# A change to a kernel

A Trainium2 kernel in raw Bass for eight cores. Each change is traced through the code before it is run; then its result is given, and at the end why.

## The reference

~~~python
import numpy as np
import jax
import jax.numpy as jnp
def _softmax(x, axis=-1):
    return jax.nn.softmax(x, axis=axis)
def _gelu(x):
    return jax.nn.gelu(x, approximate=True)
def _silu(x):
    return jax.nn.silu(x)
def _sigmoid(x):
    return jax.nn.sigmoid(x)
def _layernorm(x, axis=-1, eps=1e-05):
    m = jnp.mean(x, axis=axis, keepdims=True)
    v = jnp.var(x, axis=axis, keepdims=True)
    return (x - m) / jnp.sqrt(v + eps)
def _scatter_add(tgt, idx, src, axis=0):
    return tgt.at[idx].add(src)
def _segment_sum(src, seg, n):
    return jax.ops.segment_sum(src, seg, n)
kernel_name = 'mk_seq_preln_d1_jaxref_r4_5c32e5'
def setup_inputs(seed: int=0):
    np.random.seed(seed)
    _w = jnp.asarray
    def _L0_attn_setup():
        import jax, jax.numpy as jnp
        import numpy as np
        B, T, D, C = (4, 2048, 256, 64)
        key = jax.random.key(seed)
        k1, k2, k3 = jax.random.split(key, 3)
        out = jax.random.normal(k1, (B, T, D), jnp.float32)
        W_write = jax.random.normal(k2, (D, D), jnp.float32) / np.float32(np.sqrt(D))
        W_read = jax.random.normal(k3, (D, D), jnp.float32) / np.float32(np.sqrt(D))
        decay = jnp.float32(4.6)
        log_alpha = jnp.log(jnp.float32(0.03))
        return {'out': out, 'W_write': W_write, 'W_read': W_read, 'decay': decay, 'log_alpha': log_alpha}
    _L0_attn_in = _L0_attn_setup()
    def _L0_ffn_setup():
        import jax, jax.numpy as jnp
        import numpy as np
        HID = 256
        INTER = 1024
        RDIM = 128
        HEADS = 4
        NUM_EXPERTS = 4096
        NUM_KEYS = 128
        TOPK = 8
        B, T = (2, 512)
        key = jax.random.key(seed)
        ks = jax.random.split(key, 8)
        s = lambda fan_in: 1.0 / np.sqrt(fan_in)
        return {'hidden_states': jax.random.normal(ks[0], (B, T, HID), jnp.float32), 'Wq': jax.random.normal(ks[1], (HEADS * RDIM, HID), jnp.float32) * s(HID), 'keys': jax.random.normal(ks[2], (HEADS, NUM_KEYS, 2, RDIM // 2), jnp.float32) * s(RDIM // 2), 'down_embed': jax.random.normal(ks[3], (NUM_EXPERTS, HID), jnp.float32) * 0.02, 'up_embed': jax.random.normal(ks[4], (NUM_EXPERTS, HID), jnp.float32) * 0.02, 'Wg': jax.random.normal(ks[5], (INTER, HID), jnp.float32) * s(HID), 'Wu': jax.random.normal(ks[6], (INTER, HID), jnp.float32) * s(HID), 'Wd': jax.random.normal(ks[7], (HID, INTER), jnp.float32) * s(INTER)}
    _L0_ffn_in = _L0_ffn_setup()
    _d = {'L0_attn_out': _L0_attn_in['out'], 'L0_attn_W_write': _L0_attn_in['W_write'], 'L0_attn_W_read': _L0_attn_in['W_read'], 'L0_attn_decay': _L0_attn_in['decay'], 'L0_attn_log_alpha': _L0_attn_in['log_alpha'], 'L0_ffn_Wq': _L0_ffn_in['Wq'], 'L0_ffn_keys': _L0_ffn_in['keys'], 'L0_ffn_down_embed': _L0_ffn_in['down_embed'], 'L0_ffn_up_embed': _L0_ffn_in['up_embed'], 'L0_ffn_Wg': _L0_ffn_in['Wg'], 'L0_ffn_Wu': _L0_ffn_in['Wu'], 'L0_ffn_Wd': _L0_ffn_in['Wd']}
    _x0 = _d['L0_attn_out']
    _d['L0_attn_out'] = jax.random.normal(jax.random.fold_in(jax.random.key(seed), 1), (8, 512, 256), dtype=_x0.dtype)
    del _x0
    return _d
def reference(L0_attn_out, L0_attn_W_write, L0_attn_W_read, L0_attn_decay, L0_attn_log_alpha, L0_ffn_Wq, L0_ffn_keys, L0_ffn_down_embed, L0_ffn_up_embed, L0_ffn_Wg, L0_ffn_Wu, L0_ffn_Wd):
    def _L0_attn_ref(out, W_write, W_read, decay, log_alpha):
        import jax, jax.numpy as jnp
        import numpy as np
        B, T, D, C = (4, 2048, 256, 64)
        Bd, Td, Dd = out.shape
        nC = Td // C
        out32 = out.astype(jnp.float32)
        gamma = jax.nn.sigmoid(decay)
        log_gamma = jnp.log(gamma)
        v = out32 @ W_write.T
        wk = jnp.pad(out32[:, :-1], ((0, 0), (1, 0), (0, 0)))
        rk = out32
        p = jnp.arange(C)
        diffs = jnp.maximum(p[:, None] - 1 - p[None, :], 0)
        causal = (p[:, None] > p[None, :]).astype(jnp.float32)
        M = jnp.exp(diffs * log_gamma) * causal
        dec_inter = gamma ** p
        gw = gamma ** (C - 1 - p)
        gC = gamma ** C
        def chunk(x):
            return x.reshape(Bd, nC, C, Dd).transpose(1, 0, 2, 3)
        rk_c, wk_c, v_c = (chunk(rk), chunk(wk), chunk(v))
        def body(W, xs):
            r, w, vv = xs
            inter = jnp.einsum('bde,bce->bcd', W, r) * dec_inter[None, :, None]
            S = jnp.einsum('bcd,bed->bce', r, w)
            intra = jnp.einsum('bce,bed->bcd', S * M, vv)
            W_new = gC * W + jnp.einsum('bcd,bce->bde', vv * gw[None, :, None], w)
            return (W_new, inter + intra)
        W0 = jnp.zeros((Bd, Dd, Dd), jnp.float32)
        _, reads = jax.lax.scan(body, W0, (rk_c, wk_c, v_c))
        reads = reads.transpose(1, 0, 2, 3).reshape(Bd, Td, Dd)
        alpha = jnp.exp(log_alpha)
        return out + alpha * (reads @ W_read.T).astype(out.dtype)
    def _L0_ffn_ref(hidden_states, Wq, keys, down_embed, up_embed, Wg, Wu, Wd):
        import jax, jax.numpy as jnp
        import numpy as np
        HID = 256
        INTER = 1024
        RDIM = 128
        HEADS = 4
        NUM_EXPERTS = 4096
        NUM_KEYS = 128
        TOPK = 8
        B, T = (2, 512)
        b, t, _ = hidden_states.shape
        q = hidden_states @ Wq.T
        q = q.reshape(b, t, 2, HEADS, RDIM // 2)
        q = jnp.transpose(q, (2, 0, 1, 3, 4))
        sim = jnp.einsum('pbthn,hkpn->pbthk', q, keys)
        sx, ix = jax.lax.top_k(sim[0], TOPK)
        sy, iy = jax.lax.top_k(sim[1], TOPK)
        all_scores = (sx[..., :, None] + sy[..., None, :]).reshape(b, t, HEADS, TOPK * TOPK)
        all_indices = (ix[..., :, None] * NUM_KEYS + iy[..., None, :]).reshape(b, t, HEADS, TOPK * TOPK)
        scores, pk = jax.lax.top_k(all_scores, TOPK)
        indices = jnp.take_along_axis(all_indices, pk, axis=-1)
        down = down_embed[indices]
        up = up_embed[indices]
        w = jnp.einsum('btd,bthkd->bthk', hidden_states, down)
        w = jax.nn.silu(w) * jax.nn.softmax(scores, axis=-1)
        experts_states = jnp.einsum('bthk,bthkd->btd', w, up)
        mlp = jax.nn.silu(hidden_states @ Wg.T) * (hidden_states @ Wu.T) @ Wd.T
        return mlp + experts_states
    x = L0_attn_out
    x = x + _L0_attn_ref(_layernorm(x, axis=-1), L0_attn_W_write, L0_attn_W_read, L0_attn_decay, L0_attn_log_alpha)
    x = x + _L0_ffn_ref(_layernorm(x, axis=-1), L0_ffn_Wq, L0_ffn_keys, L0_ffn_down_embed, L0_ffn_up_embed, L0_ffn_Wg, L0_ffn_Wu, L0_ffn_Wd)
    return x
_drawn_inputs = setup_inputs
def setup_inputs(seed=0):
    import zlib
    import numpy as np
    out = dict(_drawn_inputs(seed))
    spreads = {}
    factors = {'L0_ffn_Wq': 8.0, 'L0_ffn_keys': 8.0, 'L0_ffn_down_embed': 8.0, 'L0_ffn_up_embed': 8.0}
    for name, (base, spread) in spreads.items():
        noise = np.random.default_rng([zlib.crc32(name.encode()), seed]).standard_normal(out[name].shape)
        drawn = base * np.exp(spread * noise) if base else spread * noise
        out[name] = jnp.asarray(drawn.astype(out[name].dtype))
    for name, factor in factors.items():
        out[name] = (out[name] * factor).astype(out[name].dtype)
    return out
~~~

## The kernel

This version passes the check below. Parts that the changes do not touch are left out, as marked.

~~~python
from contextlib import ExitStack
import concourse.bass as bass
from concourse import mybir
ALU = mybir.AluOpType
ACT = mybir.ActivationFunctionType
F32, F16, BF16, I32, U32 = mybir.dt.float32, mybir.dt.float16, mybir.dt.bfloat16, mybir.dt.int32, mybir.dt.uint32
AX_X = mybir.AxisListType.X
NCORES = 8
P = 128
T, D = 512, 256
NQ = T // P
KC = D // P
INTER = 1024
NIC = INTER // P
HEADS, NK, TOPK, HALF = 4, 128, 8, 64
PICKS = HEADS * TOPK
NE = 4096
NI = NE // P
EPS = 1e-5
X_SCALE = 2.0 ** 10
W_SCALE = 2.0 ** 14
P_SCALE = 2.0 ** 12
HALVES = ((0, 0), (0, 1), (1, 0))
EXPONENT = 0x7F800000
PIECE = 1024
NPIECE = 2 * KC * NE // PIECE
NDOWN = NPIECE // 2
BLOCKS = NI // NDOWN
NCHUNK = 4
CHUNK = P // NCHUNK
BUILD = CHUNK // 2
QUARTER = CHUNK // 4
LANES = 4
A_LANES = 2
PER_GROUP = 2 * BUILD * NI
ROW_WORDS = NQ * PER_GROUP // 2
NQUARTER = P // QUARTER
def dense_kernel(nc, x, wwrite, wreadT, scalars, wq, keys, down, up, wg, wu, wd,
                 ident_d, diffs_d, causal_d, iota_d, rank_d, out):
    ctx = ExitStack()
    with ctx:
        def sbuf(name, cols, dt=F32):
            return ctx.enter_context(nc.sbuf_tensor(name, [P, cols], dt))
        sems = {}
        def sem(name):
            if name not in sems:
                sems[name] = ctx.enter_context(nc.semaphore(name))
            return sems[name]
        class Region:
            def __init__(self, whole, start=0):
                self.whole, self.at = whole, start
            def take(self, n, dt=F32):
                words = n if dt in (F32, I32, U32) else n // 2
                v = self.whole[:, self.at:self.at + words]
                self.at += words
                assert self.at <= self.whole.shape[1], self.at
                return v if dt == F32 else v.bitcast(dt)
        embs = sbuf("embs", NPIECE * PIECE)
        raw_emb = embs[:, :]
        parts = embs[:, :].bitcast(F16).rearrange("p (m s c) -> p m s c", m=NPIECE, s=2)
        def down_w(s, k, i):
            at = k * BLOCKS * P + (i % BLOCKS) * P
            return parts[:, i // BLOCKS, s, at:at + P]
        def up_piece(s, m):
            if s == 1:
                return parts[:, NDOWN + m, 0]
            if m < 2:
                return homes[:, m]
            return parts[:, NDOWN + m - 2, 1]
        def up_w(s, i):
            at = (i % BLOCKS) * D
            return up_piece(s, i // BLOCKS)[:, at:at + D]
        a = Region(embs, NDOWN * PIECE)
        xin = a.take(NQ * D).rearrange("p (q d) -> p q d", q=NQ)
# ... lines 75 to 87 left out
        BLOCKS_RAW, BLOCKS_MLP = s.at // T, 20
        e = Region(zone, s.at)
        wq_sb = e.take(4 * D).rearrange("p (g d) -> p g d", g=4)
        keys_sb = e.take(4 * NK).rearrange("p (g k) -> p g k", g=4)
# ... lines 92 to 107 left out
        def a_rows(n, part, g):
            whole = a_sb[:, n].rearrange("p u (s b i r) -> p u s b i r", s=2, b=BUILD // A_LANES, r=A_LANES)
            return whole[:, :, part, g // A_LANES, :, g % A_LANES]
        def b_rows(n, g):
            return b_sb[:, n].rearrange("p (b j r) -> p b j r", b=BUILD // LANES, r=LANES)[:, g // LANES, :, g % LANES]
# ... lines 113 to 119 left out
        P_LATE = s.at
        p_late = [s.take(NI // 2 * QUARTER * NQ).rearrange("p (i t) -> p i t", i=NI // 2) for _ in range(4)]
        NSCALED = 3
        scaled_sb = sbuf("scaled", NSCALED * PIECE)
        scaled = scaled_sb[:, :].rearrange("p (n c) -> p n c", c=PIECE)
        homes = scaled[:, 2].bitcast(F16).rearrange("p (n c) -> p n c", n=2)
        squared = [scaled[:, n].bitcast(BF16) for n in (0, 1, 0, 1, 2, 2, 2)]
        squared += [late[:, P_LATE + n * PIECE:P_LATE + (n + 1) * PIECE].bitcast(BF16) for n in (0, 1, 0)]
        small = sbuf("small", 6104)
        s = Region(small)
        x2s = s.take(2 * KC * T, F16).rearrange("p (s k t) -> p s k t", s=2, k=KC)
        x1 = s.take(NQ * D).rearrange("p (q d) -> p q d", q=NQ)
        p_late += [x1[:, 2 * n:2 * n + 2].rearrange("p q d -> p (q d)").rearrange("p (i t) -> p i t", i=NI // 2) for n in range(2)]
        hit_p = small[:, s.at:s.at + PER_GROUP].bitcast(F16).rearrange("p (n s b i r) -> p n s b i r", n=2, s=2, b=BUILD // A_LANES, r=A_LANES)
        top = s.take(2 * NQ * HEADS * TOPK).rearrange("p (g q h k) -> p g q h k", g=2, q=NQ, h=HEADS)
        topi = s.take(2 * NQ * HEADS * TOPK, U32).rearrange("p (g q h k) -> p g q h k", g=2, q=NQ, h=HEADS)
        comb = s.take(HEADS * 64).rearrange("p (h a b) -> p h a b", h=HEADS, a=TOPK)
        best = s.take(NQ * PICKS).rearrange("p (q h k) -> p q h k", q=NQ, h=HEADS)
        besti = s.take(NQ * PICKS, U32)
        rank_of = s.take(2 * NQ * PICKS, U32).rearrange("p (n c) -> p n c", n=2)
        pick = rank_of.bitcast(F32)
        topf = s.take(2 * NQ * HEADS * TOPK, F16).rearrange("p (m r) -> p m r", r=8)
        past = s.take(NQ * PICKS)
        esub = s.take(NQ * PICKS)
        esum = s.take(NQ * HEADS)
        table = s.take(3 * NQ * PICKS).rearrange("p (n c) -> p n c", n=3)
        tab16 = s.take(4 * P, F16).rearrange("p (n t) -> p n t", n=4)
        hit_i = s.take(BUILD * NI, F16).rearrange("p (b i r) -> p b i r", b=BUILD // A_LANES, r=A_LANES)
        stats = s.take(NQ * 6).rearrange("p (q n) -> p q n", q=NQ)
        mv = s.take(NQ * 2).rearrange("p (q n) -> p q n", q=NQ)
        half_var, std, r0, r1, step, shift = (s.take(NQ) for _ in range(6))
        ident = s.take(P)
        rank = s.take(TOPK)
        scal = s.take(96)
        warm = s.take(P + 512, F16)
        ones = s.take(P)
        iota = warm[:, 0:P * LANES].rearrange("p (j r) -> p j r", r=LANES)
        psum = ctx.enter_context(nc.psum_tensor("psum", [P, 8 * 512], F32))
        def bank(n, count=1):
            return psum[:, 512 * n:512 * (n + count)]
        PAIR = (0, 4, 6, 2)
        SCORE_BANK = (4, 5, 0, 1)
        FOLD_BANK = (6, 7, 0, 1)
        WARM_UP = 25
        LATE_BUILDS = 5
        UP_BANK = (2, 3)
        DOWN_BANK = (6, 3)
        TABLE_BANK = 5
        KEY_SUM_BANK, W_SUM_BANK, TABLE_SUM_BANK = 6, 2, (5, 3)
        Z_BANKS = 3
        def z_bank(i):
            return bank((0, 1, 4 if i < 2 * BLOCKS else 2)[i % Z_BANKS])
        def col(n, k=1):
            return scal[:, n:n + k]
        KF, WG, WU, WD_, DN0, DN, UP, WQ, KEY = range(9)
        mx, mxr, pw, rp, ws = (10 * n for n in range(5))
        SIM_OUT, GATE_IN, H_SCALE, MLP_OUT, Z_IN0, Z_IN, PROB, EXP_OUT = range(50, 58)
        DEC, LA, NEG, POS, NAB, EXPN, LNN, LOGG, ALPHA, EPSILON = range(60, 70)
        SQUARES = 72
        UNUSED = 80
        def weight_parts(m):
            return (kf_s[:, m].rearrange("p k n -> p (k n)"), wgu_s[:, m, 0].rearrange("p k n -> p (k n)"),
                    wgu_s[:, m, 1].rearrange("p k n -> p (k n)"), wd_s[:, m].rearrange("p c d -> p (c d)"))
        LOOK = NDOWN * PIECE // 4
        DOWN_AFTER, TABLES_AFTER = (7, 19), 10
        DOWN_SUM_AFTER, UP_SUM_AFTER = 2, 17
        UP_PIECE_AFTER = (19, 20, 21, 24, 27, 29, 30, 31)
        SCATTER_AFTER = (15, 15, 18, 19, 20, 22, 26, 28)
        SCATTERS_AFTER_UP = (0, 0, 0, 2)
        EXP_AFTER = 6
        H_AFTER = (1, 2)
        DOWN_PIECE_AFTER = (3, 5, 8, 12, 16, 19)
        UP_SQUARES_AFTER = (10, 14)
        KEEP_AFTER = (16, 17, 19, 19, 21, 23)
        EARLY = 6
        ITEMS = [(n // 4, n % 4, range(0, NI // 2)) for n in range(EARLY)]
        ITEMS += [(0, n, range(NI // 2 + h * NI // 4, NI // 2 + (h + 1) * NI // 4)) for h in range(2) for n in range(4)]
        ITEMS += [(1, n, range(0, NI)) for n in (2, 3)] + [(1, n, range(NI // 2, NI)) for n in (0, 1)]
        THIRD, LAST_CUT, WHOLE, ALL_WHOLE = EARLY, EARLY + 4, EARLY + 8, len(ITEMS)
        ITEMS += [(c, e, range(0, NI)) for c in range(2, NCHUNK) for e in range(4)]
        BUILD_AFTER = (ALL_WHOLE - 1, ALL_WHOLE + 1, ALL_WHOLE + 3)
        def g_part(part, k):
            c, e, blocks = ITEMS[k]
            return g_s[:, c % 2, part, blocks[0]:blocks[-1] + 1, e * QUARTER * NQ:(e + 1) * QUARTER * NQ]
        def g_full(k):
            n = len(ITEMS[k][2]) * QUARTER * NQ
            if n < PIECE:
                at = k % 4 * PIECE // 2
                return g32[:, at:at + n].rearrange("p (i t) -> p i t", t=QUARTER * NQ)
            place = k - WHOLE + 2 if k < ALL_WHOLE else (k - ALL_WHOLE) % 4
            whole = g32[:, place * PIECE:(place + 1) * PIECE] if place < 2 else scaled[:, place - 2]
            return whole.rearrange("p (i t) -> p i t", t=QUARTER * NQ)
        def before(k):
            return k - 1 if k == ALL_WHOLE else k - 4
        def g_low_done(engine, k):
            engine.wait_ge(sem("g_lo"), k + 1)
        def g_ready(engine, c, first):
            k = {0: 3, NI // 2: THIRD + 3, 3 * NI // 4: LAST_CUT + 3}[first] if c == 0 else ALL_WHOLE + 4 * c - 5
            engine.wait_ge(sem("g_hi"), k + 1)
            g_low_done(engine, k)
        def g_low(engine, k):
            return engine.tensor_tensor(g_part(1, k), g_full(k), g_part(0, k), ALU.subtract)
        block = ctx.enter_context(nc.Block())
        @block.sync
        def _(sp):
            sp.dma_start(xin[:, 0:2].rearrange("p q d -> p (q d)"), x[:, 0:2 * D]).then_inc(sem("x_in0"), 16)
            sp.dma_start(col(DEC, 2), scalars).then_inc(sem("scal_in"), 16)
            sp.dma_start(ident, ident_d).then_inc(sem("ident_in"), 16)
            for dst, src in ((ww_sb, wwrite), (wr_sb, wreadT)):
                sp.dma_start(dst.rearrange("p k d -> p (k d)"), src).then_inc(sem("mat_in"), 16)
            sp.dma_start(diffs, diffs_d).then_inc(sem("diffs_in"), 16)
            sp.dma_start(wq_sb.rearrange("p g d -> p (g d)"), wq).then_inc(sem("wq_in"), 16)
            sp.dma_start(keys_sb.rearrange("p g k -> p (g k)"), keys).then_inc(sem("key_in"), 16)
            sp.dma_start(causal, causal_d).then_inc(sem("causal_in"), 16)
            sp.dma_start(raw_gu[:, 0:KC * INTER], wg).then_inc(sem("gate_in"), 16)
            sp.dma_start(raw_gu[:, KC * INTER:], wu).then_inc(sem("up_in"), 16)
            sp.dma_start(raw_wd, wd).then_inc(sem("wd_in"), 16)
            for n in range(4):
                sp.dma_start(raw_emb[:, n * LOOK:(n + 1) * LOOK], down[:, n * LOOK:(n + 1) * LOOK]).then_inc(sem(f"dn_in{n}"), 16)
            sp.wait_ge(sem("warmed"), 1)
            for dst, src in ((iota.rearrange("p j r -> p (j r)"), iota_d), (rank, rank_d)):
                sp.dma_start(dst, src).then_inc(sem("const_in"), 16)
            sp.wait_ge(sem("x2_lo"), 2 * KC)
            for n in range(4):
                at = NDOWN * PIECE + n * LOOK
                sp.dma_start(raw_emb[:, at:at + LOOK], up[:, n * LOOK:(n + 1) * LOOK]).then_inc(sem(f"upw_in{n}"), 16)
            sp.wait_ge(sem("gu_full"), NIC)
            for c in range(NCHUNK):
                for q in range(NQ):
                    sp.dma_start(xperm[q:P:NQ, c], x1[c * CHUNK:(c + 1) * CHUNK, q]).then_inc(sem("perm_in"), 16)
            for n in range(NQUARTER // 2):
                sp.wait_ge(sem("rows_built"), n + 1)
                if n < 2:
                    sp.wait_ge(sem("a_zero"), n + 1)
                else:
                    sp.wait_ge(sem("p_full"), 2 * (n - 2) + 2)
                rows = hit_p[:, n % 2].rearrange("p s b i r -> p (s b i r)")
                for u in range(NQ):
                    sp.dma_start(a_sb[u * PICKS:(u + 1) * PICKS, n % 2, u], rows[u * PICKS:(u + 1) * PICKS]).then_inc(sem(f"a_in{n % 2}"), 16)
            for c in range(NCHUNK):
                sp.wait_ge(sem("fin"), c + 1)
                sp.dma_start(out[c * P:(c + 1) * P], xperm[:, c]).then_inc(sem("stored"), 16)
            sp.wait_ge(sem("stored"), 16 * NCHUNK)
        @block.tensor
        def _(pe):
            def three(dst, stat, mov, ks=KC):
                n = 0
                for k in range(ks):
                    for s, m in HALVES:
                        last = pe.matmul(dst, stat(s, k), mov(m, k), start=(n == 0), stop=(n == 3 * ks - 1))
                        n += 1
                return last
# ... lines 272 to 275 left out
            def fold_attention(ec):
                pe.wait_ge(sem("mat_in"), 32)
                for k in range(KC):
                    last = pe.matmul(bank(2)[:, ec * D:(ec + 1) * D], ww_sb[:, k, ec * P:(ec + 1) * P], wr_sb[:, k, :],
                                     start=(k == 0), stop=(k == KC - 1))
                last.then_inc(sem("wc_full"), 1)
# ... lines 282 to 289 left out
            def transposed(dst, src, half, done):
                for q in (2 * half, 2 * half + 1):
                    for kc in range(KC):
                        at = (2 * kc + q % 2) * P
                        last = pe.transpose(dst[:, at:at + P], src[:, q, kc * P:(kc + 1) * P], ident)
                last.then_inc(sem(done), 1)
            pe.wait_ge(sem("ident_in"), 16)
# ... lines 297 to 309 left out
            def summed(dst, src, done):
                pe.matmul(dst, ones, src, start=True, stop=True).then_inc(sem(done), 1)
# ... lines 312 to 330 left out
            def second_transpose(half):
                pe.wait_ge(sem("x2n_first"), half + 1)
                if half == 0:
                    pe.wait_ge(sem("x2n_second"), 1)
                transposed(bank(2 + half), x2n, half, "t2_full")
# ... lines 336 to 400 left out
            def tables():
                pe.wait_ge(sem("indices"), 1)
                pe.wait_ge(sem("probs"), 1)
                for m in range(3):
                    last = pe.transpose(bank(TABLE_BANK)[:, m * P:(m + 1) * P], table[:, m, :], ident)
                last.then_inc(sem("tab_full"), 1)
            def scatter(n):
# ... lines 408 to 413 left out
                else:
                    pe.wait_ge(sem("p_used"), n - 1)
                    if n - 2 < EARLY:
                        pe.wait_ge(sem("p_late"), n - 1)
                for t in range(QUARTER):
# ... lines 419 to 437 left out
            for i in range(NI):
                z(i)
                if i == DOWN_SUM_AFTER:
                    pe.wait_ge(sem("squared"), 1)
                    pe.wait_ge(sem("mlp_free"), 6)
                    summed(bank(TABLE_SUM_BANK[0])[:, 0:1], col(mx + DN), "e_summed")
                if i == UP_SUM_AFTER:
                    pe.wait_ge(sem("upw_squared"), 1)
                    pe.wait_ge(sem("dn_scales"), 2)
                    summed(bank(TABLE_SUM_BANK[1])[:, 0:1], col(mx + UP), "e_summed")
                if i == TABLES_AFTER:
                    tables()
                for n, at in enumerate(SCATTER_AFTER):
                    if i == at:
                        scatter(n)
                if i in DOWN_AFTER:
                    mlp_down(DOWN_AFTER.index(i))
            pe.wait_ge(sem("z_out"), NI - 1)
            scattered = len(SCATTER_AFTER)
            for n in range(NQUARTER):
                c, e = n // 4, n % 4
                up_proj(c, range(e * NI // 4, (e + 1) * NI // 4))
                for _ in range(SCATTERS_AFTER_UP[n] if n < len(SCATTERS_AFTER_UP) else 1):
                    if scattered < NQUARTER:
                        scatter(scattered)
                        scattered += 1
        @block.scalar
        def _(act):
            def copy(dst, src, scale=1.0):
                return act.activation(dst, src, ACT.Copy, scale=scale)
            def load_table(func, n):
                act.activation(col(UNUSED + n), col(EPSILON), func).then_inc(sem("table_loaded"), 1)
            def root_of_variance(norm, n):
                tiles = slice(0, NQ) if norm == "ln1" else slice(2 * n, 2 * n + 2)
                act.wait_ge(sem(norm + "_var"), n + 1)
                act.activation(std[:, tiles], mv[:, tiles, 1], ACT.Sqrt, bias=col(EPSILON)).then_inc(sem(norm + "_std"), 1)
            def normalised(norm, n, dst, src, tiles, done):
                act.wait_ge(sem(norm + "_scale"), n + 1)
                for q in tiles:
                    last = act.activation(dst[:, q], src[:, q], ACT.Identity, bias=shift[:, q:q + 1], scale=r1[:, q:q + 1])
                last.then_inc(sem(done), 1)
# ... lines 479 to 492 left out
            def squares(n, src, into):
                if n >= 2:
                    act.wait_ge(sem("squares"), n)
                act.activation(squared[n][:, 0:src.shape[1]], src, ACT.Square, accum_out=into).then_inc(sem("squares"), 1)
# ... lines 497 to 508 left out
            def kf_hi(n):
                act.wait_ge(sem("kf_full"), n + 1)
                copy(kf_s[:, 0, n // 2, n % 2 * 512:(n % 2 + 1) * 512], bank(FOLD_BANK[n]), col(ws + KF)).then_inc(sem("kf_hi"), 1)
            def x2_hi(half):
                act.wait_ge(sem("t2_full"), half + 1)
                copy(x2s[:, 0].rearrange("p k (t q) -> p k q t", q=NQ)[:, :, 2 * half:2 * half + 2],
                     bank(2 + half).rearrange("p (k q t) -> p k q t", k=KC, q=2), X_SCALE).then_inc(sem("x2_hi"), 1)
            def table_squares(n):
                act.wait_ge(sem(f"dn_in{n}" if n < 4 else f"upw_in{n - 4}"), 16)
                squares(3 + n, raw_emb[:, n * LOOK:(n + 1) * LOOK], col(SQUARES + n) if n else col(mx + DN0))
# ... lines 519 to 531 left out
            def sim_out(q):
                for n in range(2):
                    act.wait_ge(sem("sim_full"), 2 * q + n + 1)
                    copy(sim[:, q, 4 * n:4 * n + 4].rearrange("p g k -> p (g k)"), bank(PAIR[q] + n),
                         col(SIM_OUT)).then_inc(sem("sim_out"), 1)
# ... lines 537 to 542 left out
            def silu_gate(c):
                act.wait_ge(sem("gu_full"), c + 1)
                if c >= 2:
                    act.wait_ge(sem("mlp_free"), c - 1)
                act.activation(gate[:, c % 2], bank(PAIR[c % 4]), ACT.Silu, scale=col(GATE_IN)).then_inc(sem("gate"), 1)
            def h_hi(c):
                act.wait_ge(sem("mlp_free"), c + 1)
                copy(h_s[:, 0, c], h32[:, c % 3]).then_inc(sem("h_hi"), 1)
            def emb_hi(m):
# ... lines 552 to 556 left out
                copy(parts[:, m, 0], scaled[:, m % NSCALED]).then_inc(sem("emb_hi"), 1)
            def up_hi_piece(m):
                if m == 0:
                    act.wait_ge(sem("upw_scales"), 1)
                    act.wait_ge(sem("emb_lo"), NDOWN - 2)
                if m >= 2:
                    act.wait_ge(sem("up_piece_lo"), m - 1)
                at = (NDOWN + m) * PIECE
                copy(up_piece(0, m), raw_emb[:, at:at + PIECE], col(ws + UP)).then_inc(sem("up_piece_hi"), 1)
            def silu_of(i):
                act.wait_ge(sem("z_full"), i + 1)
                act.activation(silu_z[:, i], z_bank(i), ACT.Silu, scale=col(Z_IN0 if i < 2 * BLOCKS else Z_IN)).then_inc(sem("z_out"), 1)
            def keep_late(n):
                act.wait_ge(sem("p_used"), n + 1)
                if n == 4:
                    act.wait_ge(sem("perm_in"), 16 * NCHUNK * NQ)
                copy(p_late[n], bank(4 + 2 * (n % 2), 2).rearrange("p (t i) -> p i t", i=NI)[:, NI // 2:]).then_inc(sem("p_late"), 1)
            def g_hi(k):
                act.wait_ge(sem("g32"), k + 1)
                if k == 0:
                    act.wait_ge(sem("z_full"), NI // 2)
                if k == 4:
                    act.wait_ge(sem("z_full"), 3 * NI // 4)
                if k == WHOLE:
                    act.wait_ge(sem("z_full"), NI)
                if ITEMS[k][0] >= 2:
                    act.wait_ge(sem("up"), ITEMS[k][0] - 1)
                copy(g_part(0, k), g_full(k)).then_inc(sem("g_hi"), 1)
            sim_out(2)
            sim_out(3)
            silu_gate(0)
            act.wait_ge(sem("down_scaled"), 1)
            copy(down_hi, raw_wd).then_inc(sem("down_hi"), 1)
            silu_gate(1)
            emb_hi(0)
            table_squares(1)
            for c in range(2, NIC):
                h_hi(c - 2)
                silu_gate(c)
                if c in (3, 5):
                    table_squares((c + 1) // 2)
                if c == 4:
                    emb_hi(1)
            act.wait_ge(sem("gate_lo"), 1)
            act.wait_ge(sem("up_lo"), 1)
            act.wait_ge(sem("down_lo"), 1)
            for i in range(NI):
                if i == BLOCKS_RAW:
                    act.wait_ge(sem("h_lo"), NIC)
                if i == BLOCKS_MLP:
                    act.wait_ge(sem("down_full"), 2)
                silu_of(i)
                if i == TABLES_AFTER:
                    act.wait_ge(sem("tab_full"), 1)
                    copy(tab16[:, 0:2], bank(TABLE_BANK)[:, 0:2 * P].rearrange("p (n t) -> p n t", n=2)).then_inc(sem("tab_ij"), 1)
                    copy(tab16[:, 2], bank(TABLE_BANK)[:, 2 * P:3 * P], P_SCALE).then_inc(sem("tab_hi"), 1)
                if i in H_AFTER:
                    h_hi(NIC - 2 + H_AFTER.index(i))
                if i in DOWN_PIECE_AFTER:
                    emb_hi(2 + DOWN_PIECE_AFTER.index(i))
                if i == EXP_AFTER:
                    act.wait_ge(sem("esub"), 1)
                    act.activation(esub, esub, ACT.Exp).then_inc(sem("exped"), 1)
                    load_table(ACT.Silu, 4)
                for n, at in enumerate(UP_SQUARES_AFTER):
                    if i == at:
                        table_squares(4 + n)
                if i in UP_PIECE_AFTER:
                    up_hi_piece(UP_PIECE_AFTER.index(i))
                for n, at in enumerate(KEEP_AFTER):
                    if i == at:
                        keep_late(n)
                        g_hi(n)
            for k in range(EARLY, len(ITEMS)):
                g_hi(k)
        @block.vector
        def _(dve):
            def chained(name):
                count = [0]
                def link(ins):
                    count[0] += 1
                    ins.then_inc(sem(name), 1)
                    dve.wait_ge(sem(name), count[0])
                return link
            def split(dst, src, scale, hi):
                return dve.scalar_tensor_tensor(dst, src, scale, hi, ALU.mult, ALU.subtract)
            def step_past():
                dve.sem_inc(sem("dve_steps"), 1)
            def moments(src, tiles):
                for q in tiles:
                    last = dve.bn_stats(stats[:, q], src[:, q])
                return last
            def variances(norm, left):
                step_past()
                for q in left:
                    last = dve.bn_aggr(mv[:, q], stats[:, q])
                last.then_inc(sem(norm + "_var"), 1)
            def norm_scale(norm, n, tiles, link):
                part = slice(tiles[0], tiles[-1] + 1)
                dve.wait_ge(sem(norm + "_var"), n + 1)
                link(dve.tensor_scalar(half_var[:, part], mv[:, part, 1], EPS, -0.5, ALU.add, ALU.mult))
                dve.wait_ge(sem(norm + "_std"), n + 1)
                link(dve.reciprocal(r0[:, part], std[:, part]))
                link(dve.tensor_tensor(step[:, part], r0[:, part], r0[:, part], ALU.mult))
                link(dve.tensor_tensor(step[:, part], step[:, part], half_var[:, part], ALU.mult))
                link(dve.scalar_tensor_tensor(r1[:, part], step[:, part], 1.5, r0[:, part], ALU.add, ALU.mult))
                dve.scalar_tensor_tensor(shift[:, part], mv[:, part, 0], -1.0, r1[:, part], ALU.mult, ALU.mult).then_inc(sem(norm + "_scale"), 1)
            def normalise(dst, src, tiles, done):
                for q in tiles:
                    last = dve.tensor_scalar(dst[:, q], src[:, q], mv[:, q, 0:1], r1[:, q:q + 1], ALU.subtract, ALU.mult)
                last.then_inc(sem(done), 1)
            def largest(n, v, done):
                dve.tensor_reduce(col(n), v, AX_X, ALU.max, apply_absolute_value=True).then_inc(sem(done), 1)
# ... lines 670 to 678 left out
            def root_scales(first, n, link, total):
                for run in root_scale_steps(first, n, total):
                    link(run())
            def log_gamma():
                dve.wait_ge(sem("ln_scal"), 1)
                dve.scalar_tensor_tensor(col(LOGG), col(POS), -1.0, col(LNN), ALU.mult, ALU.subtract).then_inc(sem("log_gamma"), 1)
# ... lines 685 to 688 left out
            def aggregate(q):
                return dve.bn_aggr(mv[:, q], stats[:, q])
# ... lines 691 to 710 left out
            def masked(s):
                dve.wait_ge(sem("s_full"), s + 1)
                dve.tensor_tensor(att[s], bank(SCORE_BANK[s])[:, 0:T - P * s], decay_tab[:, 0:T - P * s], ALU.mult).then_inc(sem("att"), 1)
# ... lines 714 to 742 left out
            KF_ORDER = (0, 2, 1, 3)
            def kf_low(n):
                at = slice(n % 2 * 512, (n % 2 + 1) * 512)
                dve.wait_ge(sem("kf_hi"), KF_ORDER.index(n) + 1)
                split(kf_s[:, 1, n // 2, at], bank(FOLD_BANK[n]), col(ws + KF), kf_s[:, 0, n // 2, at]).then_inc(sem("kf_lo"), 1)
            def x2_low(half):
                dve.wait_ge(sem("x2_hi"), half + 1)
                for k in range(KC):
                    hi, lo = (x2s[:, m, k].rearrange("p (t q) -> p q t", q=NQ)[:, 2 * half:2 * half + 2] for m in range(2))
                    split(lo, bank(2 + half)[:, 2 * k * P:2 * (k + 1) * P].rearrange("p (q t) -> p q t", q=2), X_SCALE,
                          hi).then_inc(sem("x2_lo"), 1)
            dve.wait_ge(sem("xsum"), 1)
            def after_attention(n):
                dve.wait_ge(sem("r_full"), n + 1)
                dve.tensor_tensor(x1[:, 2 * n:2 * n + 2].rearrange("p q d -> p (q d)"), bank(4 + n),
                                  xin[:, 2 * n:2 * n + 2].rearrange("p q d -> p (q d)"), ALU.add).then_inc(sem("x1"), 1)
                dve.wait_ge(sem("x1"), n + 1)
# ... lines 760 to 799 left out
            def top8_pairs(q):
                dve.wait_ge(sem("top_chain"), 4 * q + 1)
                step_past()
                for g in range(8):
                    last = dve.max_index(topi[:, g // 4, q, g % 4], top[:, g // 4, q, g % 4], sim[:, q, g])
                last.then_inc(sem("top_chain"), 1)
# ... lines 806 to 852 left out
            def softmax():
# ... lines 854 to 858 left out
                dve.tensor_tensor(table[:, 2, :].rearrange("p (g k) -> p g k", k=8), e3,
                                  esum.unsqueeze(2).to_broadcast([P, NQ * HEADS, 8]), ALU.mult).then_inc(sem("probs"), 1)
            def add_mlp(half):
                dve.wait_ge(sem("down_full"), half + 1)
                dve.wait_ge(sem("perm_in"), 16 * NCHUNK * NQ)
                for n in (2 * half, 2 * half + 1):
                    last = dve.scalar_tensor_tensor(xperm[:, n], bank(DOWN_BANK[half])[:, (n % 2) * D:(n % 2 + 1) * D], col(MLP_OUT),
                                                    xperm[:, n], ALU.mult, ALU.add)
                last.then_inc(sem("x1_mlp"), 1)
            def build(n):
                t0 = BUILD * n
                if n == 0:
                    dve.wait_ge(sem("tab_ij"), 1)
                else:
                    dve.wait_ge(sem("rows_built"), n)
                if n >= 2:
                    dve.wait_ge(sem(f"a_in{n % 2}"), 16 * NQ * (n // 2))
                def by_token(m, lanes, count):
                    part = tab16[:, m, t0:t0 + BUILD].rearrange("p (b r) -> p b r", r=lanes)
                    return part.unsqueeze(2).to_broadcast([P, BUILD // lanes, count, lanes])
                def counted(lanes, count):
                    return iota[:, 0:count, 0:lanes].unsqueeze(1).to_broadcast([P, BUILD // lanes, count, lanes])
                dve.tensor_tensor(hit_i, counted(A_LANES, NI), by_token(0, A_LANES, NI), ALU.is_equal).then_inc(sem("build_chain"), 1)
                if n == 0:
                    dve.wait_ge(sem("tab_lo"), 1)
                dve.wait_ge(sem("build_chain"), n + 1)
                for part in range(2):
                    last = dve.tensor_tensor(hit_p[:, n % 2, part], hit_i, by_token(2 + part, A_LANES, NI), ALU.mult)
                last.then_inc(sem("rows_built"), 1)
                if n >= 2:
                    dve.wait_ge(sem("p_full"), 2 * (n - 2) + 2)
                dve.tensor_tensor(b_sb[:, n % 2].rearrange("p (b j r) -> p b j r", b=BUILD // LANES, r=LANES), counted(LANES, P),
                                  by_token(1, LANES, P), ALU.is_equal).then_inc(sem("b_built"), 1)
            def product(k):
                c, e, blocks = ITEMS[k]
                n = 4 * c + e
                here = slice(blocks[0], blocks[-1] + 1)
                from_psum = blocks[0] == 0
                if from_psum:
                    dve.wait_ge(sem("p_full"), n + 1)
                else:
                    dve.wait_ge(sem("p_late"), n + 1)
                if k == 0:
                    dve.wait_ge(sem("z_out"), NI // 2)
                if k == THIRD:
                    dve.wait_ge(sem("z_out"), 3 * NI // 4)
                if k == LAST_CUT:
                    dve.wait_ge(sem("z_out"), NI)
                if k == WHOLE:
                    dve.wait_ge(sem("emb_lo"), NDOWN)
                if before(k) >= 0:
                    dve.wait_ge(sem("g_hi"), before(k) + 1)
                    g_low_done(dve, before(k))
                t0 = (c * CHUNK + e * QUARTER) * NQ
                probs = (bank(4 + 2 * (n % 2), 2).rearrange("p (t i) -> p i t", i=NI)[:, here] if from_psum else
                         p_late[n][:, blocks[0] - NI // 2:blocks[-1] + 1 - NI // 2])
                dve.scalar_tensor_tensor(g_full(k), probs, col(PROB), silu_z[:, here, t0:t0 + QUARTER * NQ],
                                         ALU.mult, ALU.mult).then_inc(sem("g32"), 1)
                if from_psum:
                    dve.wait_ge(sem("g32"), k + 1)
                    dve.sem_inc(sem("p_used"), 1)
            def g_lo(k):
                dve.wait_ge(sem("g_hi"), k + 1)
                g_low(dve, k).then_inc(sem("g_lo"), 1)
            def up_lo_piece(m):
                dve.wait_ge(sem("up_piece_hi"), m + 1)
                at = (NDOWN + m) * PIECE
                split(up_piece(1, m), raw_emb[:, at:at + PIECE], col(ws + UP), up_piece(0, m)).then_inc(sem("up_piece_lo"), 1)
            def finish(c):
                dve.wait_ge(sem("up"), c + 1)
                if c == 0:
                    dve.wait_ge(sem("x1_mlp"), 2)
                dve.scalar_tensor_tensor(xperm[:, c], bank(UP_BANK[c % 2])[:, 0:D], col(EXP_OUT), xperm[:, c],
                                         ALU.mult, ALU.add).then_inc(sem("fin"), 1)
            dve.wait_ge(sem("gate_hi"), 1)
            split(gate_lo, raw_gu[:, 0:KC * INTER], col(ws + WG), gate_hi).then_inc(sem("gate_lo"), 1)
            dve.wait_ge(sem("up_hi"), 1)
            split(up_lo, raw_up, col(ws + WU), up_hi).then_inc(sem("up_lo"), 1)
            top8_halves(0)
            dve.tensor_scalar(raw_wd, raw_wd, col(ws + WD_), None, ALU.mult).then_inc(sem("down_scaled"), 1)
            top8_pairs(0)
            top8_best(0)
            hidden(0)
            top8_halves(1)
            hidden(1)
            top8_pairs(1)
            hidden(2)
            top8_best(1)
            hidden(3)
            top8_halves(2)
            hidden(4)
            hidden(5)
            top8_pairs(2)
            dve.wait_ge(sem("squares"), 7)
            dve.tensor_copy(col(SQUARES), col(mx + DN0)).then_inc(sem("first_quarter"), 1)
            dve.wait_ge(sem("first_quarter"), 1)
            dve.tensor_reduce(col(mx + DN), col(SQUARES, 4), AX_X, ALU.add).then_inc(sem("squared"), 1)
            hidden(6)
            top8_best(2)
            hidden(7)
            top8_halves(3)
            link = chained("dn_chain")
            dve.wait_ge(sem("e_summed"), 1)
            root_scales(DN, 1, link, bank(TABLE_SUM_BANK[0])[:, 0:1])
            link(dve.tensor_scalar(col(Z_IN), col(pw + DN), 1.0 / (X_SCALE * W_SCALE), None, ALU.mult))
            link(dve.tensor_scalar(col(PROB), col(rp + DN), 16 / P_SCALE, None, ALU.mult))
            dve.sem_inc(sem("dn_scales"), 1)
            top8_pairs(3)
            top8_best(3)
            ranks()
            select()
            softmax()
            indices()
            def largest_of_up(n):
                dve.wait_ge(sem(f"upw_in{n}"), 16)
                largest(SQUARES + 4 + n, raw_emb[:, NDOWN * PIECE + n * LOOK:NDOWN * PIECE + (n + 1) * LOOK], "up_largest")
            largest_of_up(3)
            dve.wait_ge(sem("tab_hi"), 1)
            split(tab16[:, 3], bank(TABLE_BANK)[:, 2 * P:3 * P], P_SCALE, tab16[:, 2]).then_inc(sem("tab_lo"), 1)
            build(0)
            link = chained("w2_chain")
            link(dve.tensor_tensor(col(MLP_OUT), col(pw + WG), col(pw + WU), ALU.mult))
            link(dve.scalar_tensor_tensor(col(MLP_OUT), col(MLP_OUT), 8 / W_SCALE, col(pw + WD_), ALU.mult, ALU.mult))
            add_mlp(0)
            build(1)
            largest_of_up(2)
            dve.wait_ge(sem("up_largest"), 2)
            dve.tensor_tensor(col(SQUARES + 6, 2), col(SQUARES + 6, 2), col(SQUARES + 6, 2), ALU.mult).then_inc(sem("up_largest"), 1)
            dve.wait_ge(sem("up_largest"), 3)
            dve.wait_ge(sem("squares"), 9)
            dve.tensor_reduce(col(mx + UP), col(SQUARES + 4, 4), AX_X, ALU.add).then_inc(sem("upw_squared"), 1)
            build(2)
            product(0)
            product(1)
            link = chained("upw_chain")
            dve.wait_ge(sem("e_summed"), 2)
            root_scales(UP, 1, link, bank(TABLE_SUM_BANK[1])[:, 0:1])
            link(dve.tensor_scalar(col(EXP_OUT), col(pw + DN), 1.0 / 16, None, ALU.mult))
            link(dve.scalar_tensor_tensor(col(EXP_OUT), col(EXP_OUT), 1.0 / W_SCALE, col(pw + UP), ALU.mult, ALU.mult))
            dve.sem_inc(sem("upw_scales"), 1)
            product(2)
            g_lo(0)
            product(3)
            g_lo(1)
            build(3)
            up_lo_piece(0)
            up_lo_piece(1)
            g_lo(2)
            product(4)
            g_lo(3)
            product(5)
            add_mlp(1)
            up_lo_piece(2)
            build(4)
            up_lo_piece(3)
            g_lo(4)
            g_lo(5)
            up_lo_piece(4)
            up_lo_piece(5)
            product(6)
            product(7)
            product(8)
            product(9)
            g_lo(6)
            g_lo(7)
            up_lo_piece(6)
            g_lo(8)
            g_lo(9)
            up_lo_piece(7)
            for k in range(LAST_CUT, len(ITEMS)):
                product(k)
                if k not in (LAST_CUT, ALL_WHOLE):
                    g_lo(k - 1)
                if k == ALL_WHOLE - 1:
                    g_lo(k)
                if k in BUILD_AFTER:
                    build(LATE_BUILDS + BUILD_AFTER.index(k))
                if k in (ALL_WHOLE + 1, ALL_WHOLE + 5):
                    finish(ITEMS[k][0] - 2)
            g_lo(len(ITEMS) - 1)
            finish(NCHUNK - 2)
            finish(NCHUNK - 1)
        @block.gpsimd
        def _(pool):
            pool.wait_ge(sem("xhat_first"), 1)
            pool.wait_ge(sem("xhat_second"), 1)
            pool.tensor_tensor(xin, xin, xhat, ALU.add).then_inc(sem("xsum"), 1)
            pool.wait_ge(sem("causal_in"), 16)
            pool.wait_ge(sem("decay_exp"), 1)
            pool.tensor_tensor(decay_tab[:, 0:P], decay_tab[:, 0:P], causal, ALU.mult).then_inc(sem("decay_tab"), 1)
            kf_hi, gate_hi, up_hi, down_hi = weight_parts(0)
            kf_lo, gate_lo, up_lo, down_lo = weight_parts(1)
            pool.wait_ge(sem("down_hi"), 1)
            pool.tensor_tensor(down_lo, raw_wd, down_hi, ALU.subtract).then_inc(sem("down_lo"), 1)
            def emb_lo(m):
                pool.wait_ge(sem("emb_hi"), m + 1)
                pool.tensor_tensor(parts[:, m, 1], scaled[:, m % NSCALED], parts[:, m, 0], ALU.subtract).then_inc(sem("emb_lo"), 1)
            def h_lo(c):
                pool.wait_ge(sem("h_hi"), c + 1)
                pool.tensor_tensor(h_s[:, 1, c], h32[:, c % 3], h_s[:, 0, c], ALU.subtract).then_inc(sem("h_lo"), 1)
            def zero_rows(n):
                pool.wait_ge(sem("sim_full") if n == 0 else sem("topped"), 8 if n == 0 else 2)
                pool.memset(one_hot[:, n * ROW_WORDS:(n + 1) * ROW_WORDS], 0.0).then_inc(sem("a_zero"), 1)
            emb_lo(0)
            for c in range(NIC):
                h_lo(c)
                if c == 0:
                    zero_rows(0)
                if c == 2:
                    emb_lo(1)
                if c == 4:
                    zero_rows(1)
            emb_lo(2)
            pool.wait_ge(sem("indices"), 1)
            for m in range(3, NDOWN):
                emb_lo(m)
def kernel(L0_attn_out, L0_attn_W_write, L0_attn_W_read, L0_attn_decay, L0_attn_log_alpha, L0_ffn_Wq,
           L0_ffn_keys, L0_ffn_down_embed, L0_ffn_up_embed, L0_ffn_Wg, L0_ffn_Wu, L0_ffn_Wd):
    import numpy as np
# ... lines 1078 to 1080 left out
    def rows128(w):
        w = np.asarray(w)
        return np.ascontiguousarray(w.reshape(-1, 128, w.shape[1]).transpose(1, 0, 2).reshape(128, -1))
    def two_halves(w):
        return np.ascontiguousarray(w.reshape(2, 4, HALF, -1).transpose(0, 2, 1, 3).reshape(2 * HALF, -1))
    def one(v):
        return np.ascontiguousarray(np.broadcast_to(np.asarray(v).reshape(1, 1), (128, 1)))
# ... lines 1088 to 1108 left out
    arrays, args = {}, [nc.dram_tensor("in_x", [P, NQ * D], F32, kind="ExternalInput").ap()]
    for name, arr in shared:
        arrays[f"in_{name}"] = arr
        args.append(nc.dram_tensor(f"in_{name}", arr.shape, mb.dt.from_np(arr.dtype), kind="ExternalInput").ap())
    args.append(nc.dram_tensor("out_0", [T, D], F32, kind="ExternalOutput").ap())
# ... lines 1114 to 1119 left out
~~~

## The check

Each version is built for the chip and then run in the instruction-level simulator with its race detector on. The run must end, and the outputs must be finite and agree with the reference within bounds. A version can fail by a data race, a semaphore race, a deadlock, NaN or inf, wrong values, a read of memory that it has not written, or a refusal by the build. The simulator fills memory that was never written with NaN and refuses most reads of bytes that still belong to an earlier tile. The race detector takes semaphore waits and drains, with what follows from them, as order. Queue order serves between TensorE's matmuls and transposes, except in the row-tile case below; on another engine it does not order a compute instruction's write after an earlier compute instruction's read, whatever the distance. It also counts as data races, when nothing orders them, two engines on one PSUM bank and 32-partition quadrant, reads included; two matmuls from different row tiles of one tiling mode into one bank and quadrant; and two Pool instructions in which different Q7 cores both read or both write the same 16 partitions, the cores being counted from each operand's start partition. A wait on an engine's compute instruction covers its earlier compute instructions. Most reads of SBUF or PSUM bytes last written under another tensor's name are refused, padding included.

## Change 1, to the kernel above

~~~diff
--- before.py
+++ after.py
@@ -161,7 +161,6 @@
         SCORE_BANK = (4, 5, 0, 1)
         FOLD_BANK = (6, 7, 0, 1)
         WARM_UP = 25
-        LATE_BUILDS = 5
         UP_BANK = (2, 3)
         DOWN_BANK = (6, 3)
         TABLE_BANK = 5
@@ -182,22 +181,24 @@
                     wgu_s[:, m, 1].rearrange("p k n -> p (k n)"), wd_s[:, m].rearrange("p c d -> p (c d)"))
         LOOK = NDOWN * PIECE // 4
         DOWN_AFTER, TABLES_AFTER = (7, 19), 10
-        DOWN_SUM_AFTER, UP_SUM_AFTER = 2, 17
-        UP_PIECE_AFTER = (19, 20, 21, 24, 27, 29, 30, 31)
-        SCATTER_AFTER = (15, 15, 18, 19, 20, 22, 26, 28)
-        SCATTERS_AFTER_UP = (0, 0, 0, 2)
+        DOWN_SUM_AFTER, UP_SUM_AFTER = 2, 18
+        UP_PIECE_AFTER = (19, 19, 21, 22, 24, 26, 28, 29)
+        SCATTER_AFTER = (15, 15, 17, 18, 20, 21, 25, 27)
+        SCATTERS_AFTER_UP = (0, 1, 1, 0)
+        THIRD_AFTER = 28
         EXP_AFTER = 6
         H_AFTER = (1, 2)
-        DOWN_PIECE_AFTER = (3, 5, 8, 12, 16, 19)
-        UP_SQUARES_AFTER = (10, 14)
+        DOWN_PIECE_AFTER = (3, 5, 8, 18, 19, 21)
+        UP_SQUARES_AFTER = (10, 15)
         KEEP_AFTER = (16, 17, 19, 19, 21, 23)
         EARLY = 6
         ITEMS = [(n // 4, n % 4, range(0, NI // 2)) for n in range(EARLY)]
-        ITEMS += [(0, n, range(NI // 2 + h * NI // 4, NI // 2 + (h + 1) * NI // 4)) for h in range(2) for n in range(4)]
-        ITEMS += [(1, n, range(0, NI)) for n in (2, 3)] + [(1, n, range(NI // 2, NI)) for n in (0, 1)]
-        THIRD, LAST_CUT, WHOLE, ALL_WHOLE = EARLY, EARLY + 4, EARLY + 8, len(ITEMS)
+        ITEMS += [(0, n, range(NI // 2, 3 * NI // 4)) for n in range(4)]
+        ITEMS += [(1, n, range(0, NI)) for n in (2, 3)]
+        ITEMS += [(0, n, range(3 * NI // 4, NI)) for n in range(4)]
+        ITEMS += [(1, n, range(NI // 2, NI)) for n in (0, 1)]
+        THIRD, WHOLE, LAST_CUT, ALL_WHOLE = EARLY, EARLY + 4, EARLY + 6, len(ITEMS)
         ITEMS += [(c, e, range(0, NI)) for c in range(2, NCHUNK) for e in range(4)]
-        BUILD_AFTER = (ALL_WHOLE - 1, ALL_WHOLE + 1, ALL_WHOLE + 3)
         def g_part(part, k):
             c, e, blocks = ITEMS[k]
             return g_s[:, c % 2, part, blocks[0]:blocks[-1] + 1, e * QUARTER * NQ:(e + 1) * QUARTER * NQ]
@@ -621,13 +622,17 @@
                 for n, at in enumerate(UP_SQUARES_AFTER):
                     if i == at:
                         table_squares(4 + n)
-                if i in UP_PIECE_AFTER:
-                    up_hi_piece(UP_PIECE_AFTER.index(i))
+                for m, at in enumerate(UP_PIECE_AFTER):
+                    if i == at:
+                        up_hi_piece(m)
                 for n, at in enumerate(KEEP_AFTER):
                     if i == at:
                         keep_late(n)
                         g_hi(n)
-            for k in range(EARLY, len(ITEMS)):
+                if i == THIRD_AFTER:
+                    for k in range(THIRD, WHOLE):
+                        g_hi(k)
+            for k in range(WHOLE, len(ITEMS)):
                 g_hi(k)
         @block.vector
         def _(dve):
@@ -902,9 +907,8 @@
                     dve.wait_ge(sem("z_out"), NI // 2)
                 if k == THIRD:
                     dve.wait_ge(sem("z_out"), 3 * NI // 4)
-                if k == LAST_CUT:
+                if k == WHOLE:
                     dve.wait_ge(sem("z_out"), NI)
-                if k == WHOLE:
                     dve.wait_ge(sem("emb_lo"), NDOWN)
                 if before(k) >= 0:
                     dve.wait_ge(sem("g_hi"), before(k) + 1)
@@ -981,61 +985,84 @@
             link(dve.scalar_tensor_tensor(col(MLP_OUT), col(MLP_OUT), 8 / W_SCALE, col(pw + WD_), ALU.mult, ALU.mult))
             add_mlp(0)
             build(1)
+            product(0)
+            product(1)
             largest_of_up(2)
             dve.wait_ge(sem("up_largest"), 2)
             dve.tensor_tensor(col(SQUARES + 6, 2), col(SQUARES + 6, 2), col(SQUARES + 6, 2), ALU.mult).then_inc(sem("up_largest"), 1)
             dve.wait_ge(sem("up_largest"), 3)
             dve.wait_ge(sem("squares"), 9)
             dve.tensor_reduce(col(mx + UP), col(SQUARES + 4, 4), AX_X, ALU.add).then_inc(sem("upw_squared"), 1)
-            build(2)
-            product(0)
-            product(1)
+            product(2)
+            g_lo(0)
             link = chained("upw_chain")
             dve.wait_ge(sem("e_summed"), 2)
             root_scales(UP, 1, link, bank(TABLE_SUM_BANK[1])[:, 0:1])
             link(dve.tensor_scalar(col(EXP_OUT), col(pw + DN), 1.0 / 16, None, ALU.mult))
             link(dve.scalar_tensor_tensor(col(EXP_OUT), col(EXP_OUT), 1.0 / W_SCALE, col(pw + UP), ALU.mult, ALU.mult))
             dve.sem_inc(sem("upw_scales"), 1)
-            product(2)
-            g_lo(0)
             product(3)
             g_lo(1)
+            build(2)
             build(3)
             up_lo_piece(0)
-            up_lo_piece(1)
             g_lo(2)
             product(4)
             g_lo(3)
+            up_lo_piece(1)
+            add_mlp(1)
             product(5)
-            add_mlp(1)
             up_lo_piece(2)
             build(4)
+            g_lo(4)
             up_lo_piece(3)
-            g_lo(4)
+            for k in range(THIRD, WHOLE - 1):
+                product(k)
             g_lo(5)
+            product(WHOLE - 1)
             up_lo_piece(4)
             up_lo_piece(5)
-            product(6)
-            product(7)
-            product(8)
-            product(9)
-            g_lo(6)
-            g_lo(7)
+            build(5)
+            for k in range(THIRD, WHOLE):
+                g_lo(k)
+            product(10)
+            product(11)
             up_lo_piece(6)
-            g_lo(8)
-            g_lo(9)
             up_lo_piece(7)
-            for k in range(LAST_CUT, len(ITEMS)):
-                product(k)
-                if k not in (LAST_CUT, ALL_WHOLE):
-                    g_lo(k - 1)
-                if k == ALL_WHOLE - 1:
-                    g_lo(k)
-                if k in BUILD_AFTER:
-                    build(LATE_BUILDS + BUILD_AFTER.index(k))
-                if k in (ALL_WHOLE + 1, ALL_WHOLE + 5):
-                    finish(ITEMS[k][0] - 2)
-            g_lo(len(ITEMS) - 1)
+            product(12)
+            product(13)
+            g_lo(10)
+            g_lo(11)
+            g_lo(12)
+            product(14)
+            g_lo(13)
+            product(15)
+            g_lo(14)
+            product(16)
+            g_lo(15)
+            product(17)
+            g_lo(16)
+            g_lo(17)
+            product(18)
+            product(19)
+            g_lo(18)
+            build(6)
+            finish(0)
+            product(20)
+            g_lo(19)
+            product(21)
+            g_lo(20)
+            build(7)
+            product(22)
+            g_lo(21)
+            product(23)
+            g_lo(22)
+            finish(1)
+            product(24)
+            g_lo(23)
+            product(25)
+            g_lo(24)
+            g_lo(25)
             finish(NCHUNK - 2)
             finish(NCHUNK - 1)
         @block.gpsimd
~~~

### Trace

1. Hunks in order.
 - `LATE_BUILDS` removed.
 - Placement constants: `UP_SUM_AFTER` 17→18; new `UP_PIECE_AFTER`, `SCATTER_AFTER`, `SCATTERS_AFTER_UP`, `DOWN_PIECE_AFTER`, `UP_SQUARES_AFTER`; `THIRD_AFTER = 28` added.
 - `ITEMS` reordered: 0–5 early, 6–9 = c0 blocks 16–23, 10–11 = (1,2),(1,3) whole, 12–15 = c0 blocks 24–31, 16–17 = (1,0),(1,1) blocks 16–31, 18–25 = c2, c3. THIRD=6, WHOLE=10, LAST_CUT=12, ALL_WHOLE=18. `BUILD_AFTER` removed.
 - ACT: several `up_hi_piece` per trip; `g_hi(6..9)` at trip 28; the tail starts at 10.
 - `product`: the `z_out` NI wait moves to `k == WHOLE`.
 - DVE: products, builds, `g_lo`, `up_lo_piece` and finishes reordered and unrolled.

2. Do the product buffers recycle safely? With QUARTER*NQ = 32, lengths are 512 (items 0–5, 16, 17), 256 (6–9, 12–15) and 1024. Small items use g32 slot k%4; 10 and 11 give place 2 and 3, so `scaled[0]` and `scaled[1]`; 18 to 21 give g32 low, g32 high, scaled 0, scaled 1. `before(k)` is k-4, and 17 for 18. Item 12 reuses 8's slot and waits 8. Item 14 takes slot 2, last used by 6, and waits for count 11, which includes 6. Item 18 covers slots 0 and 1 (16, 17) and waits 17. Item 19 covers slots 2 and 3 (14, 15) and waits 15. Item 20 follows 10 and waits 16. All are covered by both `g_hi` and `g_lo`.

3. Are counts still in index order? DVE issues products 0 to 25 and `g_lo` 0 to 25 ascending, ACT issues `g_hi` 0–5, 6–9, 10–25, builds run 0–7, up pieces 0–7, finishes 0–3. Items with `blocks[0] == 0` are 0–5, 10, 11, 18–25, so n = 0..15 in order and `p_used` still equals n+1. `for m, at in enumerate(UP_PIECE_AFTER)` issues pieces 0 and 1 both at trip 19.

4. Is `scaled` free for item 10? `if k == WHOLE:` waits `emb_lo` NDOWN, so pieces 6 (scaled 0) and 7 (scaled 1) have been read by Pool, which itself waited for ACT. `homes` is scaled 2; `up_hi_piece(0)` waits `emb_lo` 6, the read of piece 5. That holds with `emb_hi(5)` now at 18.

5. Are down pieces ready for z? Block i uses piece i//4. `emb_hi(2..7)` sit at trips 3, 5, 8, 18, 19, 21, while pieces 2 to 7 are first needed at z 8, 12, 16, 20, 24, 28. ACT reaches trips 18, 19 and 21 with only z 18, 19 and 21 done, so no circle. The body of `emb_hi` is partly left out.

6. Suspicion: products 0 and 1 now precede `dve.wait_ge(sem("squares"), 9)`, so `p_used` no longer proves that the square scratch in `late` is finished when `keep_late` overwrites it. `table_squares(4)` is squares index 7, writing P_LATE's first piece (p_late 0, 1); `table_squares(5)` is index 8, second piece (p_late 2, 3). At trip 15 `squares(8)` makes ACT wait `squares` ≥ 8, so index 7 has completed before `keep_late(0)` at 16. `keep_late(2)` at 19 waits `p_used` 3, raised after product 2, which DVE issues after waiting for 9. Both writes are ordered.

7. Does the sum at z 18 form a circle? PE waits `upw_squared`; DVE reaches it after products 0 and 1 (scatters 0 and 1 at trip 15; `z_out` 16) and squares 9 (ACT 15). Scatter 2 at PE 17 wants `p_used` 1 and `p_late` 1: ACT 16, after z 16. Product 2 gets `p_full` 3 from that scatter; `g_lo(0)` gets `g_hi(0)` at ACT 16. Then `e_summed` 2 arrives and `upw_scales` is raised.

8. Bank 3 holds the sum, and `mlp_down(1)` at PE 19 writes bank 3. Its body is left out. In the passing order scatters 2 and 3 proved only products 0 and 1, both issued before `root_scales`, so no printed PE wait gave that order there either; the call point is unchanged and DVE needs only PE ≤ 18 and ACT ≤ 17 to finish the read. The printed lines show no new fault.

9. Middle schedule. Scatter 3 (PE 18) wants `p_late` 2 (ACT 17); product 3 follows. `build(2)` needs `a_in0` 64 and `p_full` 2; `build(3)` needs `a_in1` 64 and `p_full` 4. `up_lo_piece(0)` needs ACT 19. Scatter 4 (PE 20): `p_used` 3, `p_late` 3 (ACT 19), then product 4. `add_mlp(1)` follows PE 19. Scatter 5 (PE 21) wants count 4, reached at ACT 19; product 5. `up_lo_piece(2)` needs ACT 21, whose `up_hi_piece(2)` wants `up_piece_lo` 1. `build(4)`: `a_in0` 128, `p_full` 6. `g_lo(4)`: `g_hi(4)` waits `z_full` 24; z 23 needs an early bank release, and ACT has issued silu 21.

10. `up_lo_piece(3)`: ACT 22 wants low count 2. Product 6 wants `z_out` 24: silu 23 precedes `keep_late(5)` and depends on nothing later. Product 8 wants `g_lo` 5, issued just before. `g_lo(5)` precedes product 9, which wants count 6. Pieces 4 and 5: ACT 24 and 26 want low counts 3 and 4. `build(5)`: `p_full` 8 is scatter 7 at PE 27, wanting `p_used` 6 and `p_late` 6 (ACT 23). Closed.

11. ACT 28: `up_hi_piece(6)` wants low count 5, then `g_hi(6..9)` want g32 7 to 10; DVE issues those products before waiting on ACT 28, and piece 4 too. ACT 29 wants low count 6, piece 5. Silu 31 then allows product 10's `z_out` 32.

12. Do the early `g_hi(6..9)` overwrite weights z still reads? They write c0, and the `z_full` 16 wait of `g_hi(0)` guarded c0 as a whole before too; items 10 and 11 reach into c1's upper blocks, and `g_hi(10)` waits `z_full` NI. `g_lo` follows `g_hi`. Product 6 reads silu_z blocks 16–23 after `z_out` 24; 10 to 17 after 32.

13. `g_ready`: c0 gives 3, 9, 15, exactly the last items of blocks 0–15, 16–23, 24–31; c1 gives 17, c2 21, c3 25. The calls in `up_proj` are left out.

14. Tail on PE: after up quarters 1 and 2, scatters 8 and 9; after 4 to 9, scatters 10 to 15; none missing. Scatter 8 wants `p_used` 7 (product 10), which needs only the z loop. Quarter 3 wants item 15, independent of scatter 8. Product 18: `p_full` 9; `g_hi(18)` wants `up` 1. `build(6)`: `p_full` 10 and `a_in0` 192 (rows 4). Product 20 needs scatter 10 after quarter 4, which wants item 17 and product 18. `build(7)`: `p_full` 12. Product 23 needs scatter 13, wanting product 21. `g_lo(22)` needs `up` 2 after quarter 7, whose g items end at 17. Product 24 needs scatter 14 after quarter 8, which wants `g_lo` 22 (item 21, issued before product 23). `finish(0)` precedes it. The last, 25, has `g_lo(21)` behind it.

15. Build chain reuse: `hit_i` is guarded by `rows_built` n, `hit_p` by `a_in`, `b_sb` by `p_full`. Bank 3 for c1's output: `add_mlp(1)` precedes `g_lo(17)`, which the c1 wait includes.

16. Forecast: every count traced is met in order and each reused buffer has a wait. The riskiest new access is `keep_late(0..3)` over the square scratch, closed by `squares(8)`'s own wait and by `p_used` 3. Remaining doubt lies in left-out bodies. A pass is expected.

Verdict before the run: it passes the check (chance of passing: 80 in 100).

### Result

The version passed the check. It also gave the right result on a Trainium2 chip.

## Why change 1 passed

A near version produced NaN or inf:

~~~text
NonfiniteError: scaled has 2042 nan elements, 1.55792236328125%
~~~

From that version to this one:

~~~diff
--- before.py
+++ after.py
@@ -162,5 +162,4 @@
         FOLD_BANK = (6, 7, 0, 1)
         WARM_UP = 25
-        LATE_BUILDS = 5
         UP_BANK = (2, 3)
         DOWN_BANK = (6, 3)
@@ -624,6 +623,7 @@
                     if i == at:
                         table_squares(4 + n)
-                if i in UP_PIECE_AFTER:
-                    up_hi_piece(UP_PIECE_AFTER.index(i))
+                for m, at in enumerate(UP_PIECE_AFTER):
+                    if i == at:
+                        up_hi_piece(m)
                 for n, at in enumerate(KEEP_AFTER):
                     if i == at:
@@ -1017,7 +1017,8 @@
             g_lo(4)
             up_lo_piece(3)
-            for k in range(THIRD, WHOLE):
+            for k in range(THIRD, WHOLE - 1):
                 product(k)
             g_lo(5)
+            product(WHOLE - 1)
             up_lo_piece(4)
             up_lo_piece(5)
@@ -1032,5 +1033,5 @@
             product(13)
             g_lo(10)
-            g_lo(12 - 1)
+            g_lo(11)
             g_lo(12)
             product(14)
~~~

The easiest break is the repeated 19 in `UP_PIECE_AFTER = (19, 19, 21, 22, 24, 26, 28, 29)`. `for m, at in enumerate(UP_PIECE_AFTER)` issues pieces 0 and 1 both at trip 19, eight in all.

The near version kept `if i in UP_PIECE_AFTER: up_hi_piece(UP_PIECE_AFTER.index(i))`. `index(19)` is 0, so piece 1's high half was never written to `homes[:, 1]`, the second half of `scaled[:, 2]`. There `up_piece_hi` reached 2 with piece 2, so `up_lo_piece(1)` passed its wait. It then read the float32 words of down piece 5, that buffer's last writer, as float16.

The message fits. `homes[:, 1]` has 128 x 1024 = 131072 elements, and 2042 / 131072 is 1.55792236328125%. That is near the 1/64 expected if low halfwords of float32 are random float16 patterns. The message names only `scaled`; `up_lo_piece(1)` as the reader is likely, being the only printed read of that whole half as float16.

The rule, from the code: a counting semaphore that one engine raises in order proves that the first so many pieces issued were written, not that their indices are the expected ones.

The near version also placed `g_lo(5)` after product 9, which waits for `g_lo` 6 on the same queue. That would hang later; not run to that point. `product(WHOLE - 1)` after `g_lo(5)` cures it. The other product waits are met in index order.

The trace in hindsight. Step 3 decided it: pieces 0 and 1 both issued at trip 19; step 10 closed product 9 through `g_lo(5)`.

Step 12 rested on "the `z_full` 16 wait of `g_hi(0)` guarded c0 as a whole before too". Before, `g_hi(6)` onward followed the ACT loop, hence `z_full` 32; now trip 28 gives 29. The `g_s` layout is left out.

Step 14 is false in "needs only the z loop": product 10 also waits `emb_lo` 8, `g_hi` 7 and `g_lo` 7, all met.

Step 8 (`mlp_down`), step 9's bank release in `z`, step 5 (`emb_hi`) and step 13 (`up_proj`) rested on left-out lines. The simulator pass settles those doubts for the checker; the chip run gave the right result.

To carry over. When a placement tuple gains a repeated entry, check whether the loop reading it uses `.index`, which issues only the first, and whether the counting semaphore would let a later piece stand in for the missing one.
